# A change to a kernel

A Trainium2 kernel in raw Bass. Each change is traced through the code before it is run; then its result is given, and at the end why.

## The inputs

From the reference program:

~~~python
kernel_name = 'mk_seq_preln_d1_jaxref_r4_d938a2'
_drawn_inputs = setup_inputs
def setup_inputs(seed: int=0):
    np.random.seed(seed)
    _w = jnp.asarray
    def _L0_attn_setup():
        import jax, jax.numpy as jnp
        import numpy as np
        H = 1024
        D = H // 4
        key = jax.random.key(seed)
        k1, k2, k3, k4, k5 = jax.random.split(key, 5)
        x = jax.random.normal(k1, (4, 1024, H), dtype=jnp.float32)
        s_in = 1.0 / np.sqrt(H)
        Wqkv = jax.random.normal(k2, (H, 3 * D), dtype=jnp.float32) * s_in
        bqkv = jax.random.normal(k3, (3 * D,), dtype=jnp.float32) * 0.01
        Wo = jax.random.normal(k4, (D, H), dtype=jnp.float32) * (1.0 / np.sqrt(D))
        bo = jax.random.normal(k5, (H,), dtype=jnp.float32) * 0.01
        return {'x': x, 'Wqkv': Wqkv, 'bqkv': bqkv, 'Wo': Wo, 'bo': bo}
    _L0_attn_in = _L0_attn_setup()
    def _L0_ffn_setup():
        import jax, jax.numpy as jnp
        import numpy as np
        HID, INT, LAT, NE, K = (1024, 2048, 512, 8, 2)
        LN_EPS = 1e-05
        def _layernorm(x, gamma, beta):
            mu = jnp.mean(x, axis=-1, keepdims=True)
            var = jnp.var(x, axis=-1, keepdims=True)
            return (x - mu) * jax.lax.rsqrt(var + LN_EPS) * gamma + beta
        key = jax.random.key(seed)
        ks = jax.random.split(key, 8)
        s = lambda d: 1.0 / np.sqrt(d)
        return {'hidden_states': jax.random.normal(ks[0], (4, 512, HID), jnp.float32), 'gate_w': jax.random.normal(ks[1], (HID, NE), jnp.float32) * s(HID), 'up_w': jax.random.normal(ks[2], (HID, INT), jnp.float32) * s(HID), 'down_w': jax.random.normal(ks[3], (INT, HID), jnp.float32) * s(INT), 'fc1_w': jax.random.normal(ks[4], (HID, LAT), jnp.float32) * s(HID), 'fc2_w': jax.random.normal(ks[5], (LAT, HID), jnp.float32) * s(LAT), 'expert_w': jax.random.normal(ks[6], (LAT, LAT), jnp.float32), 'ln_gamma': jnp.ones((HID,), jnp.float32), 'ln_beta': jnp.zeros((HID,), jnp.float32)}
    _L0_ffn_in = _L0_ffn_setup()
    _d = {'L0_attn_x': _L0_attn_in['x'], 'L0_attn_Wqkv': _L0_attn_in['Wqkv'], 'L0_attn_bqkv': _L0_attn_in['bqkv'], 'L0_attn_Wo': _L0_attn_in['Wo'], 'L0_attn_bo': _L0_attn_in['bo'], 'L0_ffn_gate_w': _L0_ffn_in['gate_w'], 'L0_ffn_up_w': _L0_ffn_in['up_w'], 'L0_ffn_down_w': _L0_ffn_in['down_w'], 'L0_ffn_fc1_w': _L0_ffn_in['fc1_w'], 'L0_ffn_fc2_w': _L0_ffn_in['fc2_w'], 'L0_ffn_expert_w': _L0_ffn_in['expert_w'], 'L0_ffn_ln_gamma': _L0_ffn_in['ln_gamma'], 'L0_ffn_ln_beta': _L0_ffn_in['ln_beta']}
    _x0 = _d['L0_attn_x']
    _d['L0_attn_x'] = jax.random.normal(jax.random.fold_in(jax.random.key(seed), 1), (2, 2048, 1024), dtype=_x0.dtype)
    del _x0
    return _d
def setup_inputs(seed=0):
    import zlib
    import numpy as np
    out = dict(_drawn_inputs(seed))
    spreads = {'L0_ffn_ln_gamma': (1.0, 0.2), 'L0_ffn_ln_beta': (0.0, 0.1)}
    factors = {'L0_attn_bqkv': 4.043, 'L0_attn_bo': 5.323}
    for name, (base, spread) in spreads.items():
        noise = np.random.default_rng([zlib.crc32(name.encode()), seed]).standard_normal(out[name].shape)
        drawn = base * np.exp(spread * noise) if base else spread * noise
        out[name] = jnp.asarray(drawn.astype(out[name].dtype))
    for name, factor in factors.items():
        out[name] = (out[name] * factor).astype(out[name].dtype)
    return out
~~~

## The kernel

This version passes the check below. Parts that the changes do not touch are left out, as marked.

~~~python
from contextlib import ExitStack
import concourse.bass as bass
from concourse import mybir
ALU = mybir.AluOpType
ACT = mybir.ActivationFunctionType
AX = mybir.AxisListType
F32 = mybir.dt.float32
F32R = mybir.dt.float32r
I32 = mybir.dt.int32
H = 1024
S = 2048
NB = 2
# ... lines 13 to 16 left out
NBK = 4
PER = 140
UP = (1, 2, 6, 3, 7, 5, 4)
DOWN = [(1, 2, 6, 3, 7, 4, 5)] * 3 + [(1, 2, 6, 5, 3, 7, 4)]
LAST = NBK * PER - 10
# ... lines 22 to 31 left out
    def up(self, key):
        assert self.keys[self.n // self.parts] == key, (key, self.keys[self.n // self.parts])
        self.n += 1
        return self.sem, self.by
# ... lines 36 to 38 left out
    def up(self):
        self.n += 1
        return self.sem, 1
    def now(self):
        return self.sem, self.n
class Waits:
    def __init__(self, eng):
        self.eng, self.met = eng, {}
    def wait_ge(self, sem, value):
        if self.met.get(id(sem), 0) < value:
            self.met[id(sem)] = value
            self.eng.wait_ge(sem, value)
def prep_steps():
    rate = [0.8] + [16 / 12] * 3 + [19 / 12] * 3 + [2]
    at, due, n = {}, 0.0, 0
    for c in range(8):
        for slot in range(12):
# ... lines 56 to 61 left out
            while due >= 1:
                due -= 1
                if n < 120:
                    at[c, slot].append(n)
                    n += 1
    return at
def hop_order(n):
# ... lines 69 to 71 left out
    for s in range(70):
        if s + 3 < (60 if fin else 70):
            out.append((s, s + 3))
        if fin:
# ... lines 76 to 82 stand in the diff
            return ctx.enter_context(nc.semaphore(name))
        def ev(name, keys, by=1, parts=1):
            return Event(sem(name), keys, by, parts)
        def dma(name, keys, parts=1):
            return Event(sem(name), keys, 16, parts)
        def sb(name, shape, kb, dt=F32):
            return nc.alloc_sbuf_tensor_at(name, shape, dt, offset=BASE + int(kb * KB))
# ... lines 90 to 92 left out
        gst = sb("gst", [128, 2, 8, 8], 216)
# ... lines 94 to 96 left out
        dm1 = sb("dm1", [128, 16], 219.625)
# ... lines 98 to 100 left out
        dif1 = sb("dif1", [128, 16], 219.875)
# ... lines 102 to 152 left out
        bob = sb("bob", [128, 1024], 188)
# ... lines 154 to 161 left out
              "21": sb("hq21", [128, 10, 512], 52), "22": sb("hq22", [128, 10, 512], 72)}
        def pair(name, kb):
            return [sb(name + p, [128, 512], kb + d, F32R) for p, d in (("h", 0), ("l", 2))]
        hring = [pair(f"hr{i}", 192 + 4 * i) for i in range(3)]
# ... lines 166 to 171 stand in the diff
        oq = {n: sb(n, [128, 4, 512], kb) for n, kb in (("o11", 136), ("oe", 144), ("o21", 152), ("ox", 172))}
# ... lines 173 to 178 left out
        of = out.rearrange("b s h -> (b s) h")
# ... lines 180 to 188 left out
        PT_DVE = [(0, 1), (0, 3), (1, 0), (1, 2), (15, 0), (15, 2), (31, 0), (31, 2)]
# ... lines 190 to 201 stand in the diff
        HOPKEYS = [(n, i) for n in range(NBK) for _, i in HOPS[n]]
# ... lines 203 to 225 left out
        p_up = ev("p_up", [(n, s) for n in range(NBK) for s in range(70)])
# ... lines 227 to 236 left out
        a_wo = ev("a_wo", [0])
# ... lines 238 to 244 stand in the diff
        a_act = ev("a_act", [k for n in range(NBK) for k in acts(n)])
        a_e = ev("a_e", [(n, c) for n in range(NBK) for c in range(10)])
        a_oe = ev("a_oe", [(n, t) for n in range(NBK) for t in range(4)])
        a_mid = ev("a_mid", [(t, hh) for t in (2, 3) for hh in range(2)])
# ... lines 249 to 256 stand in the diff
        v_turn = ev("v_turn", SLABS)
        v_slab = ev("v_slab", SLAB_DVE)
        v_qk = ev("v_qk", [(c, ct) for c in range(8) for ct in (2, 3, 0, 1)])
# ... lines 260 to 266 stand in the diff
        v_sum = ev("v_sum", GS)
# ... lines 268 to 270 left out
        v_rs2 = ev("v_rs2", PAIRS)
# ... lines 272 to 278 stand in the diff
        v_x = ev("v_x", [k for k in XKEYS if k not in X_POOL])
        v_xs = ev("v_xs", [(0, *k) for k in (("T3", 0), ("T2", 0), ("T3", 1), ("T2", 1), ("T4", 0), ("T4", 1))]
                  + [(n, name, i) for n in range(1, NBK) for name in ("T3", "T2", "T4", "T1") for i in range(2)])
        v_up = ev("v_up", [k for n in range(NBK) for p in UP[1:] for c in range(10)
                           for k in ([(n, p, c, "21"), (n, p, c)] if p == 5 else [(n, p, c)])])
        v_hf = ev("v_hf", [k for n in range(NBK) for k in fins(n)])
# ... lines 285 to 291 stand in the diff
                     5: ["ox"] if fin else ["ox", "oe"]}
            return [(n, p, o, t) for p in DOWN[n][1:6 if fin else 7] for o in names[p] for t in range(4)]
# ... lines 294 to 300 left out
        g_stg = ev("g_stg", sorted([k for k in STG if k not in STG_DVE],
                                   key=lambda k: STG.index(k) - 2 * (k == ("et", 3))))
        g_slab = ev("g_slab", [k for k in SLABS if k not in SLAB_DVE])
        g_prep = ev("g_prep", [(i, k) for i in range(40) if i % 3 != 2 for k in range(3)])
        g_wo = ev("g_wo", [0])
# ... lines 306 to 312 stand in the diff
        g_hop = ev("g_hop", H_POOL)
        g_xb = ev("g_xb", [(n, t) for n in range(NBK)
# ... lines 315 to 321 stand in the diff
        d_e2 = dma("d_e2", range(4), 2)
        d_pb = [dma(f"d_pb{b}", [k for i in range(b, 40, 5) for k in ([(i, 0), (i, 1)] if i >= 20 else [(i, 1)])])
                for b in range(5)]
        d_ps = [dma(f"d_ps{b}", range(b, 40, 5)) for b in range(5)]
        d_ksp = dma("d_ksp", range(4), 2)
# ... lines 327 to 334 stand in the diff
        d_x = [dma(f"d_x{i}", range(i, 32, 2)) for i in range(2)]
        d_x1 = [dma(f"d_x1{i}", range(i, 32, 2)) for i in range(2)]
# ... lines 337 to 344 stand in the diff
                 for t in range(8)]
# ... lines 346 to 349 left out
        def prep_done(i, k=2):
# ... lines 351 to 358 stand in the diff
            return v_hop[n, i] if (n, i) in v_hop else g_hop[n, i]
        def hop_at(n, p, c):
            return hop_lo(n, 10 * DOWN[n].index(p) + c)
        def h_sum(n, name, c):
            return v_hs[n, name, c] if (n, name, c) in v_hs else g_hs[n, name, c]
        def h_fin(n, q, c):
            return v_hf[n, q, c] if (n, q, c) in v_hf else a_act[n, q, c]
# ... lines 366 to 375 left out
        def pe_slot(K):
            n, k = divmod(K, PER)
            return p_up[n, k] if k < 70 else p_dn[n, k - 70, 3]
# ... lines 379 to 405 left out
        def xop_of(n, p):
            if p in (1, 2):
# ... lines 408 to 414 stand in the diff
            fin = n == NBK - 1
# ... lines 416 to 420 left out
        def stg_parts(k):
            t = stageA[STG_BUF[STG.index(k)]]
# ... lines 423 to 444 left out
        def pt_parts(g, u):
            src = land(g)[:, :].rearrange("p (i s b) -> p s i b", i=4, b=32)[:, 4 * u:4 * u + 4]
            hi, lo = (pt[g // 2 % 2][p][:, 4 * u:4 * u + 4, 128 * (g % 2):128 * (g % 2) + 128]
                      .rearrange("p s (i b) -> p s i b", b=32) for p in range(2))
            return hi, lo, src
        def at_parts(d):
# ... lines 451 to 457 stand in the diff
        def hop_parts(n, i):
            hi, lo = hslot(n, i)
            return hi[:, :], lo[:, :], hq[h_of[DOWN[n][i // 10]]][:, i % 10, :]
        block = ctx.enter_context(nc.Block())
        @block.sync
        def _(eng):
            w = Waits(eng)
            def load_cut(dst, done, key, src, g0=0, g1=16):
                for i in range(4):
                    eng.dma_start(dst[32 * i:32 * i + 32, g0:g1, :],
                                  src[32 * g0:32 * g1, 256 * i:256 * i + 256].rearrange("(g b) h -> b g h", b=32)
                                  ).then_inc(*done.up(key))
            def load_x(c, done, g0=0, g1=16):
                eng.dma_start(XI[c % 2][:, g0:g1, :], xc[c][:, g0:g1, :]).then_inc(*done.up(c))
# ... lines 472 to 513 left out
            def qload(C):
                qc = 8 * ORDER[C // 8] + C % 8
                w.wait_ge(*d_qsp[qc // 2])
                eng.dma_start(qs[C % 2][:, :, :, :].rearrange("p l d c -> p (l d c)").bitcast(F32),
                              qd[qc].rearrange("p l d c -> p (l d c)")).then_inc(*d_q[C % 2].up(C))
# ... lines 519 to 544 left out
            def store1(C):
                for i in range(2):
                    g = 2 * C + i
                    w.wait_ge(*v_stt[C, 2 * i + 1])
                    eng.dma_start(x1d[tok(g):tok(g) + 128, :], x1t[i][:, :]).then_inc(*d_x1[i].up(g))
            def store2(C, i):
                g = 2 * C + i
                w.wait_ge(*g_x2[g])
                eng.dma_start(x2d[tok(g):tok(g) + 128, :], x2n[C][i][:, :]).then_inc(*d_x2[i].up(g))
            def load_k(kb):
                w.wait_ge(*p_s[15, kb])
                for p in range(2):
                    eng.dma_start(kT[p][:, kb, :, :].rearrange("p d c -> p (d c)").bitcast(F32),
                                  kd[p, kb]).then_inc(*d_kl[kb].up(0))
            def load_v(d):
                w.wait_ge(*p_pv[7, d])
                for p in range(2):
                    eng.dma_start(vv[p][:, d, :, :].rearrange("p k c -> p (k c)").bitcast(F32),
                                  vd[p, d].rearrange("p k c -> p (k c)")).then_inc(*d_vl[d].up(0))
# ... lines 564 to 566 left out
# ... lines 567 to 573 stand in the diff
            for c in range(8):
                b, kb = divmod(c, 4)
                for j in range(8):
# ... lines 577 to 582 left out
                    if c == 7 and j == 4:
                        for i in range(35, 40):
                            w.wait_ge(*d_ps[i % 5][i])
# ... lines 586 to 592 stand in the diff
                    w.wait_ge(*v_qk[c, 3])
                    for p in range(2):
                        eng.dma_start(kd[p, kb], kT[p][:, kb, :, :].rearrange("p d c -> p (d c)").bitcast(F32)
                                      ).then_inc(*d_ksp.up(c))
                w.wait_ge(*v_qk[c, 1])
                for c2 in range(2):
                    eng.dma_start(qd[2 * c + c2].rearrange("p l d c -> p (l d c)"),
# ... lines 600 to 605 left out
                if b == 0:
                    w.wait_ge(*v_v[c, 3])
# ... lines 608 to 622 stand in the diff
                elif p in (2, 3):
                    src = (down1[c] if c < 6 else e2d[c - 6])[:, p - 2, :]
# ... lines 625 to 633 stand in the diff
                    w.wait_ge(*d_x2[g % 2][g])
                load_cut(x2_of(n, u), d_in[u], (n, part + parts - 1), x2d[rows(n, u):rows(n, u) + 512, :],
# ... lines 636 to 638 left out
            for C in range(1, 17):
# ... lines 640 to 673 left out
                if C == 15:
                    for k in range(3):
                        fetch(k)
                if C == 16:
                    for k in range(3, 6):
                        fetch(k)
# ... lines 680 to 682 left out
            def load_x1(n, t, buf):
                r = rows(n, 0) + 128 * t
                eng.dma_start(buf[:, :], x1d[r:r + 128, :]).then_inc(*d_xr[t].up(n))
            def store_out(n, t, buf):
# ... lines 687 to 694 stand in the diff
                    turnover(PER * n + s)
                    if n == 0:
# ... lines 697 to 709 left out
                        if s == 12:
                            w.wait_ge(*v_tp[31, 3])
                            eng.dma_start(gam[:, :], gamma.partition_broadcast(128)).then_inc(*d_gb.up(0))
                        if s == 16:
                            eng.dma_start(bet[:, :], beta.partition_broadcast(128)).then_inc(*d_gb.up(1))
# ... lines 715 to 730 left out
                for s in range(60 if fin else 70):
                    turnover(PER * n + 70 + s)
                    if not fin:
                        if s < 4:
                            w.wait_ge(*p_up[n, 69])
# ... lines 736 to 739 left out
                        if s in (40, 45):
# ... lines 741 to 743 left out
                            else:
                                w.wait_ge(*p_up[0, 59])
# ... lines 746 to 749 left out
                    elif s < 4:
                        t = 4 + s
                        w.wait_ge(*p_up[n, 59])
# ... lines 753 to 765 left out
            for t, hh in ((7, 0), (7, 1), (6, 0), (6, 1)):
                r, cols = rows(n, 0) + 128 * t, slice(512 * hh, 512 * hh + 512)
                w.wait_ge(*v_last[t, hh])
                eng.dma_start(of[r:r + 128, cols], xrl[t][:, cols]).then_inc(*d_out[t].up((n, hh)))
# ... lines 770 to 774 left out
        def _(eng):
            w = Waits(eng)
            def stage_hi(k):
                hi, _, src = stg_parts(k)
                w.wait_ge(*d_st[STG_BUF[STG.index(k)]][k])
                eng.copy(hi, src).then_inc(*a_stg.up(k))
# ... lines 781 to 784 left out
            def e2_store(lt):
                for hh in range(2):
                    w.wait_ge(*a_e2[lt, hh])
                for hh in range(2):
                    eng.dma_start(e2d[lt, :, hh, :], e2s[lt][:, 512 * hh:512 * hh + 512]).then_inc(*d_e2.up(lt))
            def slab_hi(c, j):
                hi, _, src = slab_parts(j)
# ... lines 792 to 794 left out
                eng.copy(hi, src).then_inc(*a_slab.up((c, j)))
# ... lines 796 to 805 left out
            def pt_hi(g):
                for u in range(4):
                    hi, _, src = pt_parts(g, u)
# ... lines 809 to 812 left out
                    eng.copy(hi, src).then_inc(*a_pt.up((g, u)))
            def at_hi(C, d):
                hi, _, src = at_parts(d)
# ... lines 816 to 819 left out
# ... lines 820 to 835 stand in the diff
                w.wait_ge(*x_from(n, p, j))
                eng.copy(hi, src).then_inc(*a_x.up((n, p, j)))
            def hop_hi(n, i):
                hi, _, src = hop_parts(n, i)
                p, c = DOWN[n][i // 10], i % 10
                w.wait_ge(*h_from(n, p, c))
                if n == NBK - 1 and i >= 60:
                    w.wait_ge(*hop_at(n, 5 if i < 63 else 3 if i < 68 else 7, 9))
                elif i >= 3:
                    w.wait_ge(*p_dn[n, i - 3, 3])
                elif n:
                    w.wait_ge(*p_up[n, 59])
                else:
# ... lines 849 to 856 stand in the diff
                p, c = UP[(s - 1) // 10], (s - 1) % 10
# ... lines 858 to 885 left out
            for c in range(8):
# ... lines 887 to 903 left out
                for ct in (2, 3, 0, 1):
                    hi, _, src = qk_parts(c, ct)
# ... lines 906 to 912 left out
                    eng.activation(hi, src, ACT.Identity, bias=bias[:, ct:ct + 1], scale=1.0).then_inc(*a_qk.up((c, ct)))
                for t in range(4):
# ... lines 915 to 917 left out
                    hi, _, src = v_parts(c, t)
# ... lines 919 to 923 left out
                    eng.copy(hi, src).then_inc(*a_v.up((c, t)))
# ... lines 925 to 927 left out
            for C in range(1, 16):
# ... lines 929 to 935 left out
                else:
                    exps(even)
                    pt_hi(even - 1)
                    if C == 1:
                        w.wait_ge(*d_wo[0])
# ... lines 941 to 956 left out
            for n in range(NBK):
                fin = n == NBK - 1
                for s in range(70):
                    turnover(PER * n + s)
                    squared(n, s)
                    if s < 10:
                        w.wait_ge(*p_up[n, s])
# ... lines 964 to 982 left out
                    if 31 <= s < 35:
                        w.wait_ge(*p_up[n, 29])
                        x_hi(n, 7, s - 31)
                    if 40 <= s < 44:
                        w.wait_ge(*p_up[n, 39])
                        x_hi(n, 5, s - 40)
                    if 50 <= s < 54:
                        w.wait_ge(*p_up[n, 49])
# ... lines 991 to 993 left out
                for s in range(60 if fin else 70):
# ... lines 995 to 1005 left out
                    if not fin:
                        if s in (51, 53, 55, 57):
                            for c in (8, 9):
                                w.wait_ge(*hop_at(n, 7, c))
                            x_hi(n + 1, 1, (s - 51) // 2)
                        if s in (60, 62, 64, 66):
                            for c in (8, 9):
                                w.wait_ge(*hop_at(n, 4, c))
# ... lines 1014 to 1030 left out
        def _(eng):
# ... lines 1032 to 1035 left out
            def low(parts, ready, done):
                hi, lo, src = parts
                w.wait_ge(*ready)
                eng.tensor_tensor(lo, src, hi.bitcast(F32), ALU.subtract).then_inc(*done)
            def rsqrt(step, v, y, t, last, done):
# ... lines 1041 to 1048 left out
                if step % 3 == 0:
                    return chain(eng.scalar_tensor_tensor(t, t, -0.5, v, ALU.mult, ALU.mult))
                ins = eng.scalar_tensor_tensor(y, t, 1.5, y, ALU.add, ALU.mult)
                if step < 10:
                    return chain(ins)
                ins.then_inc(*done)
# ... lines 1055 to 1059 left out
            def aggr1(c, last, g0, g1):
                w.wait_ge(*last)
# ... lines 1062 to 1068 stand in the diff
                w.wait_ge(*p_stat[c, "a"])
# ... lines 1070 to 1073 left out
                chain(eng.tensor_tensor(difp, mv1[:, :, 0], pv[:, :, 0], ALU.subtract))
                chain(eng.tensor_tensor(dif1[:, :], mv1[:, :, 0], pv[:, :, 0], ALU.subtract))
# ... lines 1076 to 1082 stand in the diff
                w.wait_ge(*v_mean1[0])
# ... lines 1084 to 1087 left out
                last = chain(eng.tensor_scalar(rst1[:, :].bitcast(I32), tmpp.bitcast(I32), -1, 0x5F3759DF, ALU.mult,
                                               ALU.add))
                for step in range(3):
                    w.wait_ge(*last)
                    last = chain(eng.tensor_tensor(tmpp, varp, rst1[:, :], ALU.mult))
                    w.wait_ge(*last)
                    last = chain(eng.scalar_tensor_tensor(tmpp, tmpp, -0.5, rst1[:, :], ALU.mult, ALU.mult))
# ... lines 1095 to 1099 left out
            def nbias1(c):
                w.wait_ge(*v_rst[c])
                eng.scalar_tensor_tensor(nb1[:, :], ps[:, 6, 0:32].rearrange("p (a b) -> p a b", b=2)[:, :, 0], -1.0,
                                         rst1[:, :], ALU.mult, ALU.mult).then_inc(*v_nb.up(c))
# ... lines 1104 to 1150 left out
            def neg_max(g):
# ... lines 1152 to 1156 left out
                eng.tensor_scalar(nm[:, 0:1], nm[:, 4:5], -1.0 / 16, None, ALU.mult).then_inc(*v_nm.up(g))
# ... lines 1158 to 1178 left out
            def residual(C, u):
# ... lines 1180 to 1187 left out
                eng.scalar_tensor_tensor(x1t[i][:, cols], ps[:, wo_bank(C, u), :], rinv[:, g % 8:g % 8 + 1],
                                         xt[i][:, cols], ALU.mult, ALU.add).then_inc(*v_stt.up((C, u)))
# ... lines 1190 to 1290 left out
            def up_evac(n, s):
# ... lines 1292 to 1294 left out
                w.wait_ge(*p_up[n, s])
                if p == 2:
# ... lines 1297 to 1300 left out
                    if n:
                        w.wait_ge(*v_up[n, 2, c])
                        eng.scalar_tensor_tensor(h["11"], h["11"], 0.0, h["11"], ALU.max, ALU.mult
                                                 ).then_inc(*v_hf.up((n, "11", c)))
# ... lines 1305 to 1313 left out
                elif p == 5:
# ... lines 1315 to 1320 left out
                    if c < 6:
                        w.wait_ge(*v_up[n, 5, c, "21"])
                        eng.scalar_tensor_tensor(h["21"], h["21"], 0.0, h["21"], ALU.max, ALU.mult
                                                 ).then_inc(*v_hf.up((n, "21", c)))
                    else:
                        w.wait_ge(*v_up[n, 5, c])
                        w.wait_ge(*v_sbc[n, 1])
                        eng.tensor_tensor(h["22"], h["22"], sbc[:, 1, :], ALU.mult).then_inc(*v_hf.up((n, "22", c)))
                elif p == 4:
# ... lines 1330 to 1332 left out
                    if c < 6:
                        eng.scalar_tensor_tensor(h["12"], h["12"], 0.0, h["12"], ALU.max, ALU.mult
                                                 ).then_inc(*v_hf.up((n, "12", c)))
                    else:
                        w.wait_ge(*v_sbc[n, 0])
                        eng.tensor_tensor(h["12"], h["12"], sbc[:, 0, :], ALU.mult).then_inc(*v_hf.up((n, "12", c)))
            def h_add(n, name, c):
# ... lines 1340 to 1343 left out
                elif name == "S2":
                    w.wait_ge(*h_sum(n, "S1", c))
                    w.wait_ge(*h_fin(n, "11", c))
                    w.wait_ge(*hop_at(n, 1, c))
                elif name == "S4":
                    w.wait_ge(*h_fin(n, "12", c))
                    w.wait_ge(*h_sum(n, "S2", c))
                    w.wait_ge(*hop_at(n, 2, c))
                else:
                    w.wait_ge(*h_fin(n, "22", c))
                    w.wait_ge(*h_sum(n, "S2", c))
                    w.wait_ge(*hop_at(n, 6, c))
                    w.wait_ge(*h_sum(n, "S4", c))
                eng.tensor_tensor(hq[o][:, c, :], hq[a][:, c, :], hq[b][:, c, :], op).then_inc(*v_hs.up((n, name, c)))
# ... lines 1358 to 1367 stand in the diff
                if hh:
# ... lines 1369 to 1374 left out
            def down_sum(n, p, o, x, op, *ready):
                i = DOWN[n].index(p)
# ... lines 1377 to 1470 left out
            for c in range(8):
                for j in range(8):
# ... lines 1473 to 1490 left out
                    elif c < 7:
# ... lines 1492 to 1501 left out
                        if j == 7:
# ... lines 1503 to 1512 stand in the diff
                        eng.tensor_copy(bvb[:, d, :], bias[:, 4 + d:5 + d].to_broadcast([128, 128])).then_inc(*v_bvb.up(0))
                for ct in (2, 3, 0, 1):
                    hi, lo, src = qk_parts(c, ct)
                    w.wait_ge(*a_qk[c, ct])
                    eng.scalar_tensor_tensor(lo, src, bias[:, ct:ct + 1], hi.bitcast(F32), ALU.add, ALU.subtract
                                             ).then_inc(*v_qk.up((c, ct)))
                for t in range(4):
                    low(v_parts(c, t), a_v[c, t], v_v.up((c, t)))
# ... lines 1521 to 1548 left out
# ... lines 1549 to 1557 stand in the diff
# ... lines 1558 to 1628 left out
# ... lines 1629 to 1635 stand in the diff
# ... lines 1636 to 1641 left out
                        if s in (10, 11):
                            w.wait_ge(*p_up[0, 9])
# ... lines 1644 to 1679 left out
# ... lines 1680 to 1686 stand in the diff
# ... lines 1687 to 1760 left out
        def _(eng):
            w = Waits(eng)
            def low(parts, ready, done):
                hi, lo, src = parts
                w.wait_ge(*ready)
                eng.tensor_tensor(lo, src, hi.bitcast(F32), ALU.subtract).then_inc(*done)
# ... lines 1767 to 1793 left out
            def pt_low(g, *us):
                for u in us:
                    low(pt_parts(g, u), a_pt[g, u], g_pt.up((g, u)))
            def norm2(C, i):
# ... lines 1798 to 1806 left out
                eng.tensor_scalar(x2n[C][i][:, :], x1t[i][:, :], nm2[:, i:i + 1], rst2[:, i:i + 1], ALU.add, ALU.mult
                                  ).then_inc(*g_x2.up(g))
# ... lines 1809 to 1815 stand in the diff
                                          ).then_inc(*g_xadd.up(2 * C + i))
# ... lines 1817 to 1825 stand in the diff
                o, a, b, op = h_sums[name]
                if name == "S2":
                    w.wait_ge(*h_sum(n, "S1", c))
                    w.wait_ge(*h_fin(n, "11", c))
                    w.wait_ge(*hop_at(n, 1, c))
                elif name == "S4":
                    w.wait_ge(*h_fin(n, "12", c))
                    w.wait_ge(*h_sum(n, "S2", c))
                    w.wait_ge(*hop_at(n, 2, c))
                else:
                    w.wait_ge(*h_fin(n, "22", c))
                    w.wait_ge(*h_sum(n, "S2", c))
                    w.wait_ge(*hop_at(n, 6, c))
# ... lines 1839 to 1966 left out
        def _(eng):
# ... lines 1968 to 1972 left out
            def e2_part(k, lt, hh):
# ... lines 1974 to 1976 left out
# ... lines 1977 to 1983 stand in the diff
                    w.wait_ge(*(v_nb if c < 3 else v_rst)[c - 1])
# ... lines 1985 to 1991 stand in the diff
# ... lines 1992 to 2083 left out
                            s_unit(t, u)
# ... lines 2085 to 2091 stand in the diff
                    w.wait_ge(*v_stt[C - 1, d if C in (6, 14) else 3 * d])
# ... lines 2093 to 2101 left out
            def wo_half(C, u, d):
                i, hh = divmod(u, 2)
# ... lines 2104 to 2131 left out
            def up_mm(n, s):
# ... lines 2133 to 2139 stand in the diff
                    w.wait_ge(*(a_exp[31, s] if s < 2 else v_stt[14, s] if s < 4 else v_stt[15, (0, 1, 3)[s - 4]]))
# ... lines 2141 to 2144 left out
                for j in range(4):
                    w.wait_ge(*x_lo(n, p, j))
                    ins = mm3(ps[:, bank, :], wv[0][:, j, :], wv[1][:, j, :], hi[:, j, :], lo[:, j, :], j == 0, j == 3)
                ins.then_inc(*p_up.up((n, s)))
# ... lines 2149 to 2154 left out
            def folded_bias():
                w.wait_ge(*d_wo[0])
# ... lines 2157 to 2194 left out
            pv(15, 1)
# ... lines 2196 to 2202 stand in the diff
                    w.wait_ge(*v_m8[n, 0])
# ... lines 2204 to 2206 left out
                for k, src in enumerate((xq[1, 1], xq[0, 1]) if u else (xq[0, 0], xq[1, 0])):
                    for j in range(4):
                        ins = eng.matmul(ps[32 * j:32 * j + 8, 7, :], gst[:, u, 4 * k + j, :], src[:, j, :],
# ... lines 2210 to 2215 left out
            def down_freed(n, i, t):
                if i >= 2:
                    p = DOWN[n][i - 2]
# ... lines 2219 to 2226 left out
            def down_mm(n, s, ts):
# ... lines 2228 to 2234 stand in the diff
                        w.wait_ge(*down_freed(n, i, t))
# ... lines 2236 to 2252 left out
def kernel(**inputs):
# ... lines 2254 to 2263 left out
    up = interleave(_np.concatenate([v["L0_ffn_up_w"], v["L0_ffn_fc1_w"]], axis=1))
# ... lines 2265 to 2284 left out
    for name, a in lay.items():
        a = _np.ascontiguousarray(a)
        arrays[f"in_{name}_dram"] = a
        args.append(nc.dram_tensor(f"in_{name}_dram", a.shape, _mybir.dt.from_np(a.dtype), kind="ExternalInput").ap())
# ... lines 2289 to 2295 stand in the diff
    r = _run(nc, [arrays], core_ids=[0])
    return r.results[0]["out_0_dram"]
~~~

## The check

Each version is built for the chip and then run in the instruction-level simulator with its race detector on. The run must end, and the outputs must be finite and agree with the reference within bounds. A version can fail by a data race, a semaphore race, a deadlock, NaN or inf, wrong values, a read of memory that it has not written, or a refusal by the build. The simulator fills memory that was never written with NaN and refuses most reads of bytes that still belong to an earlier tile.

## Change 1, to the kernel above

~~~diff
--- before.py
+++ after.py
@@ -76,7 +76,7 @@
             out += [(s, 60 + i) for i in range(10) if late[i] == s]
     return out
 def layer(nc, x, xc, wqkv, bqkv, wo, bo, gate, upw, down0, down1, expt, fc2, gamma, beta, quad_c,
-          x1d, x2d, qd, kd, vd, e2d, ups, downs, out):
+          x1d, x2d, qd, kd, vd, e2d, ups, downs, wsp, out):
     ctx = ExitStack()
     with ctx:
         def sem(name):
@@ -166,6 +166,10 @@
         wring = [pair(f"wr{i}", kb) for i, kb in enumerate((180, 184, 128))]
         wlast = [pair(f"wz{i}", kb) for i, kb in enumerate((20, 24, 28, 112, 116, 120, 124, 188, 52, 56))]
         hlast = [pair(f"hz{i}", kb) for i, kb in enumerate((60, 64, 68, 32, 36, 40, 44, 48, 92, 96))]
+        wboth = [sb(f"wb{i}", [128, 1024], kb) for i, kb in enumerate((180, 184, 128))]
+        wring4 = [pair("wr3", 208), wring[2], wring[0], wring[1]]
+        wboth4 = [sb("wb3", [128, 1024], 208), wboth[2], wboth[0], wboth[1]]
+        wlastb = [sb(f"wzb{i}", [128, 1024], kb) for i, kb in enumerate((20, 24, 28, 112, 116, 120, 124, 188, 52, 56))]
         stageF = [sb(f"stf{i}", [128, 512], 208 + 2 * i) for i in range(3)]
         gam = sb("gam", [128, 1024], 132)
         bet = sb("bet", [128, 1024], 160)
@@ -190,12 +194,9 @@
         GS = range(32)
         PAIRS = range(16)
         QUARTERS = range(4)
-        TURN = {K: [K + 3] for K in range(LAST - 3)}
+        LATE = {}
         for i, s in enumerate((31, 33, 35, 37, 39, 41, 43, 45, 47, 49)):
-            TURN.setdefault(LAST - 60 + s, []).append(LAST + i)
-        WSEQ = [0, 1, 2] + [k for K in sorted(TURN) for k in TURN[K]]
-        WAT = {K: i for i, K in enumerate(WSEQ)}
-        W_DVE = [K for K in WSEQ if K >= LAST and K % 2]
+            LATE.setdefault(LAST - 60 + s, []).append(LAST + i)
         XKEYS = [(n, p, j) for n in range(NBK) for p in UP for j in range(4)]
         X_POOL = [k for k in XKEYS if k[0] == 0 and k[1] != 4]
         HOPS = [hop_order(n) for n in range(NBK)]
@@ -238,7 +239,7 @@
         a_exp = ev("a_exp", [(g, kb) for g in GS for kb in QUARTERS])
         a_pt = ev("a_pt", [(g, u) for g in GS for u in QUARTERS])
         a_at = ev("a_at", [(C, d) for C in PAIRS for d in range(2)])
-        a_w = ev("a_w", WSEQ)
+        a_w = ev("a_w", range(PER))
         a_x = ev("a_x", XKEYS)
         a_hop = ev("a_hop", HOPKEYS)
         a_relu = Chain(sem("a_relu"))
@@ -249,8 +250,7 @@
         a_fin = ev("a_fin", [(t, hh) for t in (2, 3) for hh in range(2)])
         v_chain = Chain(sem("v_chain"))
         v_stg = ev("v_stg", STG_DVE)
-        v_agg = ev("v_agg", range(8))
-        v_dm = ev("v_dm", range(8))
+        v_mom = ev("v_mom", [(c, of) for c in range(8) for of in ("means", "deviation")])
         v_rst = ev("v_rst", range(8))
         v_nb = ev("v_nb", [0, 1])
         v_norm = ev("v_norm", range(8))
@@ -260,7 +260,7 @@
         v_v = ev("v_v", [(c, t) for c in range(8) for t in range(4)])
         v_prep = ev("v_prep", [(i, k) for i in range(2, 40, 3) for k in range(3)])
         v_bvb = ev("v_bvb", [0], 1, 2)
-        v_bob = ev("v_bob", [0])
+        v_once = ev("v_once", ["gate", "bob"])
         v_mx = ev("v_mx", [(g, kb) for g in GS for kb in QUARTERS])
         v_nm = ev("v_nm", GS)
         v_tp = ev("v_tp", [(g, kb) for g in GS for kb in QUARTERS])
@@ -272,7 +272,6 @@
         v_at = ev("v_at", [(C, d) for C in PAIRS for d in range(2)])
         v_pt = ev("v_pt", PT_DVE)
         v_t2 = ev("v_t2", [(n, u, j) for n in range(NBK) for u in range(2) for j in range(8)])
-        v_g = ev("v_g", [0])
         v_lt = ev("v_lt", [(n, u) for n in range(NBK) for u in range(2)])
         v_m8 = ev("v_m8", [(n, u) for n in range(NBK) for u in range(2)])
         v_sbc = ev("v_sbc", [(n, u) for n in range(NBK) for u in range(2)])
@@ -285,7 +284,6 @@
         v_hs = ev("v_hs", [k for n in range(NBK) for k in [(n, "S1", c) for c in range(10)]
                            + [(n, *k) for s in range(70) for k in H_SUMS[n, s] if n == NBK - 1]])
         v_hop = ev("v_hop", [k for k in HOPKEYS if k not in H_POOL])
-        v_w = ev("v_w", W_DVE)
         def sums_of(n):
             fin = n == NBK - 1
             names = {2: ["o11"], 6: ["oe"], 3: ["o21" if fin else "ox"], 7: ["oe", "ox"] if fin else ["oe"], 4: ["o21"],
@@ -306,7 +304,7 @@
         g_xadd = ev("g_xadd", GS, 1, 2)
         g_pt = ev("g_pt", [(g, u) for g in GS for u in QUARTERS if (g, u) not in PT_DVE])
         g_x2 = ev("g_x2", GS)
-        g_w = ev("g_w", [K for K in WSEQ if K not in W_DVE])
+        g_w = ev("g_w", range(PER))
         g_x = ev("g_x", X_POOL)
         g_xs = ev("g_xs", [(0, "T1", i) for i in range(2)])
         g_hs = ev("g_hs", [(n, *k) for n in range(NBK - 1) for s in range(70) for k in H_SUMS[n, s]])
@@ -315,7 +313,7 @@
                            for t in (range(8) if n < NBK - 1 else (4, 5, 6, 7, 2, 3, 0, 1))])
         g_mid = ev("g_mid", [(t, hh) for t in (2, 3) for hh in range(2)])
         g_fin = ev("g_fin", [(t, hh) for t in (2, 3) for hh in range(2)])
-        d_cst = dma("d_cst", [0], 2)
+        d_cst = dma("d_cst", [0], 3)
         d_xh = dma("d_xh", [0])
         d_xi = [dma(f"d_xi{i}", [c for c in range(8) if c % 2 == i]) for i in range(2)]
         d_st = [dma(f"d_st{i}", [k for k, b in zip(STG, STG_BUF) if b == i]) for i in range(8)]
@@ -327,8 +325,7 @@
         d_vsp = dma("d_vsp", range(4), 2)
         d_qsp = dma("d_qsp", range(8), 2)
         d_q = [dma(f"d_q{i}", range(i, 16, 2)) for i in range(2)]
-        d_bo = dma("d_bo", [0])
-        d_wo = dma("d_wo", [0])
+        d_wo = dma("d_wo", [0], 2)
         d_sh = [dma(f"d_sh{h}", ks, 4) for h, ks in enumerate((range(31), (1, 17), (31,)))]
         d_kl = [dma(f"d_kl{kb}", [0], 2) for kb in range(4)]
         d_vl = [dma(f"d_vl{d}", [0], 2) for d in range(2)]
@@ -337,8 +334,9 @@
         d_x2 = [dma(f"d_x2{i}", range(i, 32, 2)) for i in range(2)]
         d_in = [dma(f"d_in{u}", [(0, 1), (0, 3)] * (u == 0) + [(n, k) for n in range(1 - u, NBK) for k in range(4)], 4)
                 for u in range(2)]
-        d_sf = [dma(f"d_sf{i}", WSEQ[i::3]) for i in range(3)]
-        d_gate = dma("d_gate", [0])
+        d_sf = [dma(f"d_sf{i}", [K for K in range(LAST) if K % (3 if K < PER else 4) == i]) for i in range(4)]
+        d_ws = [dma(f"d_ws{i}", range(i, PER, 3)) for i in range(3)]
+        d_wz = dma("d_wz", [0], 10)
         d_gb = dma("d_gb", [0, 1])
         d_xr = [dma(f"d_xr{t}", range(NBK)) for t in range(8)]
         d_out = [dma(f"d_out{t}", list(range(NBK - 1)) + [(NBK - 1, hh) for hh in range(2 if t > 5 else 1)])
@@ -351,8 +349,8 @@
             return v_prep[i, k] if i % 3 == 2 else g_prep[i, k]
         def pt_lo(g, u):
             return v_pt[g, u] if (g, u) in v_pt else g_pt[g, u]
-        def w_lo(K):
-            return v_w[K] if K in v_w else g_w[K]
+        def w_ready(K):
+            return g_w[K] if K < PER else d_sf[K % 4][K] if K < LAST else d_wz[0]
         def x_lo(n, p, j):
             return v_x[n, p, j] if (n, p, j) in v_x else g_x[n, p, j]
         def hop_lo(n, i):
@@ -408,7 +406,7 @@
                 return xop_next[p] if n else xop_first[n, p]
             return xopA if p in (6, 7, 4) else xopB if n else xopC
         def w_of(K):
-            return wlast[K - LAST] if K >= LAST else wring[K % 3]
+            return wlast[K - LAST] if K >= LAST else wring4[K % 4] if K >= PER else wring[K % 3]
         def hslot(n, i):
             return hlast[i - 60] if n == NBK - 1 and i >= 60 else hring[(70 * n + i) % 3]
         def o_of(n, t, hh):
@@ -451,7 +449,7 @@
             return aT[0][:, d, :], aT[1][:, d, :], ps[:, 6 + d, 0:256]
         def w_parts(K):
             hi, lo = w_of(K)
-            return hi[:, :], lo[:, :], stageF[WAT[K] % 3][:, :]
+            return hi[:, :], lo[:, :], stageF[K % 3][:, :]
         def x_parts(n, p, j):
             hi, lo = xop_of(n, p)
             return hi[:, j, :], lo[:, j, :], xq[x_at[p]][:, j, :]
@@ -567,7 +565,7 @@
             eng.dma_start(quad[:, :], quad_c).then_inc(*d_cst.up(0))
             load_x(0, d_xi[0], 8, 16)
             eng.dma_start(bias[:, :], bqkv).then_inc(*d_cst.up(0))
-            eng.dma_start(gst[:, 0, :, :], gate).then_inc(*d_gate.up(0))
+            eng.dma_start(gst[:, 0, :, :], gate).then_inc(*d_cst.up(0))
             for k in STG[6:15]:
                 load_stage(k)
             load_x(1, d_xi[1])
@@ -586,7 +584,7 @@
                         w.wait_ge(*slab_lo(7, 4))
                         qload(0)
                         qload(1)
-                        eng.dma_start(bob[:, :], bo.partition_broadcast(128)).then_inc(*d_bo.up(0))
+                        eng.dma_start(bob[:, :], bo.partition_broadcast(128)).then_inc(*d_wo.up(0))
                         w.wait_ge(*v_turn[6, 7])
                         eng.dma_start(wos[:, :, :], wo).then_inc(*d_wo.up(0))
                 if b == 0:
@@ -608,15 +606,13 @@
                     for p in range(2):
                         eng.dma_start(vd[p].rearrange("d p k c -> p d k c")[:, :, 4 * kb:4 * kb + 4, :],
                                       vv[p][:, :, 4 * kb:4 * kb + 4, :].bitcast(F32)).then_inc(*d_vsp.up(c))
-            def fetch(i):
-                if i >= len(WSEQ):
+            def fetch(K):
+                if K >= PER:
                     return
-                K = WSEQ[i]
-                n, k = divmod(K, PER)
-                p, c = (UP if k < 70 else DOWN[n])[k % 70 // 10], k % 10
-                if k < 70 and p in (1, 2, 4):
+                p, c = (UP if K < 70 else DOWN[0])[K % 70 // 10], K % 10
+                if K < 70 and p in (1, 2, 4):
                     src = upw[c][:, {1: 0, 2: 1, 4: 3}[p], :]
-                elif k < 70:
+                elif K < 70:
                     src = ups[c][:, {7: 0, 3: 1, 5: 2, 6: 3}[p], :]
                 elif p == 1:
                     src = down0[c][:, 0, :]
@@ -625,9 +621,32 @@
                 else:
                     src = downs[c][:, {5: 0, 7: 1, 4: 2, 6: 3}[p], :]
                 w.wait_ge(*pt_lo(30, 3))
-                if i >= 3:
-                    w.wait_ge(*w_lo(WSEQ[i - 3]))
-                eng.dma_start(stageF[i % 3][:, :], src).then_inc(*d_sf[i % 3].up(K))
+                if K >= 3:
+                    w.wait_ge(*g_w[K - 3])
+                eng.dma_start(stageF[K % 3][:, :], src).then_inc(*d_sf[K % 3].up(K))
+            def keep(K):
+                w.wait_ge(*g_w[K])
+                eng.dma_start(wsp[K], wboth[K % 3][:, :]).then_inc(*d_ws[K % 3].up(K))
+            def fetch_split(K):
+                n, k = divmod(K, PER)
+                kept = k if k < 70 else 70 + 10 * DOWN[0].index(DOWN[n][k % 70 // 10]) + k % 10
+                w.wait_ge(*d_ws[kept % 3][kept])
+                if K == PER:
+                    w.wait_ge(*g_w[PER - 1])
+                elif K < PER + 4:
+                    w.wait_ge(*pe_slot(K - 4))
+                    w.wait_ge(*d_ws[(K - 4) % 3][K - 4])
+                elif K < LAST:
+                    w.wait_ge(*pe_slot(K - 4))
+                elif K < LAST + 8:
+                    w.wait_ge(*p_up[NBK - 1, 69])
+                    w.wait_ge(*v_hf[NBK - 1, "12", 9])
+                else:
+                    w.wait_ge(*hop_at(NBK - 1, 5, 9))
+                if K < LAST:
+                    eng.dma_start(wboth4[K % 4][:, :], wsp[kept]).then_inc(*d_sf[K % 4].up(K))
+                else:
+                    eng.dma_start(wlastb[K - LAST][:, :], wsp[kept]).then_inc(*d_wz.up(0))
             def load_x2(n, u, part, parts=1):
                 for k in range(part, part + parts):
                     g = 8 * n + 4 * u + k
@@ -687,8 +706,15 @@
                 r = rows(n, 0) + 128 * t
                 eng.dma_start(of[r:r + 128, :], buf[:, :]).then_inc(*d_out[t].up((n, 0) if n == NBK - 1 else n))
             def turnover(K):
-                for k in TURN.get(K, ()):
-                    fetch(WAT[k] + 3)
+                if K + 3 < PER:
+                    fetch(K + 6)
+                    keep(K + 3)
+                if PER <= K + 4 < LAST:
+                    fetch_split(K + 4)
+                for k in LATE.get(K, ()):
+                    fetch_split(k)
+            for K in range(3):
+                keep(K)
             for n in range(NBK):
                 fin = n == NBK - 1
                 for s in range(70):
@@ -820,16 +846,12 @@
                 eng.copy(hi, src).then_inc(*a_at.up((C, d)))
             def w_hi(K):
                 hi, _, src = w_parts(K)
-                w.wait_ge(*d_sf[WAT[K] % 3][K])
+                w.wait_ge(*d_sf[K % 3][K])
                 if K < 3:
                     w.wait_ge(*d_sh[2][31])
-                elif K < LAST:
+                else:
                     w.wait_ge(*pe_slot(K - 3))
-                elif K < LAST + 8:
-                    w.wait_ge(*p_up[NBK - 1, 69])
-                    w.wait_ge(*v_hf[NBK - 1, "12", 9])
-                else:
-                    w.wait_ge(*hop_at(NBK - 1, 5, 9))
+                    w.wait_ge(*d_ws[(K - 3) % 3][K - 3])
                 eng.copy(hi, src).then_inc(*a_w.up(K))
             def x_hi(n, p, j):
                 hi, _, src = x_parts(n, p, j)
@@ -849,8 +871,8 @@
                     w.wait_ge(*v_t2[0, 0, 7])
                 eng.copy(hi, src).then_inc(*a_hop.up((n, i)))
             def turnover(K):
-                for k in TURN.get(K, ()):
-                    w_hi(k)
+                if K + 3 < PER:
+                    w_hi(K + 3)
             def squared(n, s):
                 if s == 0:
                     return
@@ -1062,7 +1084,7 @@
                 for g in range(g0, g1):
                     ins = eng.bn_aggr(mv1[:, g, :], st1[:, g, :])
                     if g == 15:
-                        ins.then_inc(*v_agg.up(c))
+                        ins.then_inc(*v_mom.up((c, "means")))
             varp, tmpp, difp = (ps[:, 6, 64 + 16 * i:80 + 16 * i] for i in range(3))
             def diff1(c):
                 pv = ps[:, 6, 0:32].rearrange("p (a b) -> p a b", b=2)
@@ -1076,7 +1098,7 @@
                 chain(eng.tensor_scalar(nmean1[:, :], pv[:, :, 0], -1.0, None, ALU.mult))
                 v_mean1[0] = chain(eng.tensor_scalar(var1[:, :], pv[:, :, 1], EPS, None, ALU.add))
                 w.wait_ge(*v_mean1[0])
-                eng.tensor_tensor(dm1[:, :], difp, dif1[:, :], ALU.mult).then_inc(*v_dm.up(c))
+                eng.tensor_tensor(dm1[:, :], difp, dif1[:, :], ALU.mult).then_inc(*v_mom.up((c, "deviation")))
             v_mean1 = [None]
             def rstd1(c):
                 w.wait_ge(*p_stat[c, "b"])
@@ -1358,10 +1380,6 @@
             def hop_low(n, i):
                 if (n, i) in v_hop:
                     low(hop_parts(n, i), a_hop[n, i], v_hop.up((n, i)))
-            def w_low(K):
-                for k in TURN.get(K, ()):
-                    if k in v_w:
-                        low(w_parts(k), a_w[k], v_w.up(k))
             st3_at = {}
             def stats3(n, t, hh):
                 p, o = (2, "o11") if t < 4 else (4, "o21")
@@ -1503,10 +1521,10 @@
                             norm1(c + 1, range(8, 16))
                     prep(c, j)
                     if c == 1 and j == 5:
-                        w.wait_ge(*d_gate[0])
+                        w.wait_ge(*d_cst[0])
                         eng.tensor_tensor(gst[:, 1, 0:4, :], gst[:, 0, 0:4, :], gst[:, 0, 4:8, :], ALU.add)
                         eng.tensor_scalar(gst[:, 1, 4:8, :], gst[:, 0, 0:4, :], -1.0, None, ALU.mult
-                                          ).then_inc(*v_g.up(0))
+                                          ).then_inc(*v_once.up("gate"))
                 if c == 0:
                     w.wait_ge(*d_cst[0])
                     for d in range(2):
@@ -1549,9 +1567,9 @@
             for u in (1, 3):
                 pt_low(0, u)
             w.wait_ge(*p_bob[0])
-            w.wait_ge(*d_bo[0])
+            w.wait_ge(*d_wo[0])
             eng.tensor_tensor(bob[:, :], ps[:, 6:8, :].rearrange("p a b -> p (a b)"), bob[:, :], ALU.add
-                              ).then_inc(*v_bob.up(0))
+                              ).then_inc(*v_once.up("bob"))
             for u in (0, 2):
                 pt_low(1, u)
             turns(2)
@@ -1629,7 +1647,6 @@
             for n in range(NBK):
                 fin = n == NBK - 1
                 for s in range(70):
-                    w_low(PER * n + s)
                     if s >= 10:
                         up_evac(n, s)
                     if n == 0:
@@ -1680,7 +1697,6 @@
                     if s >= 67:
                         hop_low(n, s - 67)
                 for s in range(60 if fin else 70):
-                    w_low(PER * n + 70 + s)
                     if s % 10 == 9:
                         down_evac(n, DOWN[n][s // 10])
                     for at, i in HOPS[n]:
@@ -1809,7 +1825,7 @@
             def xadd(C, *rows_of):
                 for i in rows_of or range(2):
                     w.wait_ge(*d_x[i][2 * C + i])
-                    w.wait_ge(*v_bob[0])
+                    w.wait_ge(*v_once["bob"])
                     for hh in range(2):
                         cols = slice(512 * hh, 512 * hh + 512)
                         eng.tensor_tensor(xt[i][:, cols], xt[i][:, cols], bob[:, cols], ALU.add
@@ -1817,9 +1833,8 @@
             def w_low(K):
                 low(w_parts(K), a_w[K], g_w.up(K))
             def turnover(K):
-                for k in TURN.get(K, ()):
-                    if k in g_w:
-                        w_low(k)
+                if K + 3 < PER:
+                    w_low(K + 3)
             def x_low(n, p, j):
                 low(x_parts(n, p, j), a_x[n, p, j], g_x.up((n, p, j)))
             def h_add(n, name, c):
@@ -1977,7 +1992,7 @@
                 if k == 3:
                     ins.then_inc(*p_e2.up((lt, hh)))
             def combine1a(c):
-                w.wait_ge(*v_agg[c])
+                w.wait_ge(*v_mom[c, "means"])
                 w.wait_ge(*d_cst[0])
                 if c:
                     w.wait_ge(*a_e2[3, 1])
@@ -1985,7 +2000,7 @@
                 eng.matmul(ps[:, 6, 0:32], quad[:, :], mv1[:, :, :].rearrange("p a b -> p (a b)"), start=True, stop=True
                            ).then_inc(*p_stat.up((c, "a")))
             def combine1b(c):
-                w.wait_ge(*v_dm[c])
+                w.wait_ge(*v_mom[c, "deviation"])
                 eng.matmul(ps[:, 6, 32:48], quad[:, :], dm1[:, :], start=True, stop=True).then_inc(*p_stat.up((c, "b")))
             for a, b, ready in ((eth, f2h, a_stg["f2", 0, 0]), (etl, f2h, stg_lo(("et", 0))),
                                 (eth, f2l, stg_lo(("f2", 0, 0)))):
@@ -2085,7 +2100,7 @@
             def pv(C, d):
                 src = pt[C % 2]
                 if C == 0:
-                    w.wait_ge(*v_bob[0])
+                    w.wait_ge(*v_once["bob"])
                 elif C == 15:
                     w.wait_ge(*v_at[C - 1, d])
                 else:
@@ -2133,7 +2148,7 @@
                 bank, p = up_bank(n, s), UP[s // 10]
                 wv = [a[:, :].rearrange("p (j c) -> p j c", j=4) for a in w_of(PER * n + s)]
                 hi, lo = xop_of(n, p)
-                w.wait_ge(*w_lo(PER * n + s))
+                w.wait_ge(*w_ready(PER * n + s))
                 if s >= 7:
                     w.wait_ge(*up_freed(n, s - 7))
                 elif n == 0:
@@ -2196,7 +2211,7 @@
             outputs(15)
             up_mm(0, 0)
             def gate_shares(n, u):
-                w.wait_ge(*v_g[0])
+                w.wait_ge(*v_once["gate"])
                 if u:
                     for j in range(4):
                         w.wait_ge(*x_lo(n, 7, j))
@@ -2228,7 +2243,7 @@
                 i, c = divmod(s, 10)
                 hh, hl = hslot(n, s)
                 ah, al = w_of(PER * n + 70 + s)
-                w.wait_ge(*w_lo(PER * n + 70 + s))
+                w.wait_ge(*w_ready(PER * n + 70 + s))
                 w.wait_ge(*hop_lo(n, s))
                 for t in ts:
                     if c == 0:
@@ -2289,7 +2304,7 @@
     f32 = _mybir.dt.float32
     for name, shape in (("x1d", (4096, 1024)), ("x2d", (4096, 1024)), ("qd", (16, 128, 2, 2, 256)),
                         ("kd", (2, 4, 128, 1024)), ("vd", (2, 2, 128, 16, 128)), ("e2d", (4, 128, 2, 512)),
-                        ("ups", (10, 128, 4, 512)), ("downs", (10, 128, 4, 512))):
+                        ("ups", (10, 128, 4, 512)), ("downs", (10, 128, 4, 512)), ("wsp", (PER, 128, 1024))):
         args.append(nc.dram_tensor(name, shape, f32, kind="Internal").ap())
     args.append(nc.dram_tensor("out_0_dram", v["L0_attn_x"].shape, f32, kind="ExternalOutput").ap())
     layer(nc, *args)
~~~

### Trace

1. The hunks in order:
   - `layer` gains `wsp`.
   - New SBUF aliases: `wboth` (180, 184, 128), `wring4`/`wboth4` (adding 208) and `wlastb`.
   - `TURN`, `WSEQ`, `WAT` and `W_DVE` go, and `LATE` keeps the ten last weights.
   - `a_w` and `g_w` shrink to `range(PER)`, and `v_w` goes.
   - `v_agg`/`v_dm` become `v_mom`, and `v_bob`/`v_g` become `v_once`.
   - `d_cst` takes 3 parts and replaces `d_gate`. `d_wo` takes 2 parts and replaces `d_bo`.
   - `d_sf` has four semaphores. `d_ws` (3) and `d_wz` (10 parts) are new.
   - `w_lo` becomes `w_ready`, and `w_of` and `w_parts` use new rings.
   - SP gains `keep` and `fetch_split`. The `w_hi` and `w_low` turnovers stop at K = 139.
   - The DVE `w_low` calls go.
   - Waits are renamed on DVE, Pool and PE.
   - The DRAM tensor `wsp` (140, 128, 1024) is added.

2. Aliases. `pair` puts h at kb and l at kb+2, each 512×4 = 2 KiB. `wboth[i]` is 4 KiB at the same kb, so columns 0–511 are hi and 512–1023 are lo. `wring4 = [wr3, wring[2], wring[0], wring[1]]` matches `wboth4` entry by entry, and `wlastb` repeats the kb list of `wlast`. `wr3` covers 208–212, which is `stf0` and `stf1`. `gst` at 216 is untouched. Both names give the same bytes.

3. Is `wsp` in the right argument place? The loop appends it after `downs` and before `out`, and the signature has `downs, wsp, out`. `PER` is module level. This closes.

4. First phase, K = 0..139.
   - At `turnover(0)` SP runs `fetch(6)`, which waits `g_w[3]`, then `keep(3)`.
   - ACT's `w_hi(3)` waits `d_sf[0][3]`, `pe_slot(0)` and `d_ws[0][0]`. `keep(0)` is issued in `for K in range(3): keep(K)` before the loop, and waits only for `g_w[0]`, which `fetch(3)` already awaited at C == 16.
   - In general `w_hi(K+3)` needs `keep(K)`, issued at SP's turnover K−3. No cycle appears.
   - At K = 133, `fetch(139)` and `keep(136)`. At K = 136, `fetch(142)` returns and `keep(139)` runs. All 140 are kept, in key order.

5. Can the DMA of `keep` race a rewrite of its slot? ACT's hi write of K+3 waits `d_ws[K%3][K]`. Pool's lo write waits `a_w[K+3]`, so it follows as well. `keep(K)` waits `g_w[K]`, and Pool waited for `a_w[K]` first, so both halves are complete. Successive increments of one `d_ws` semaphore: `keep(K+3)` waits for `g_w[K+3]`, which follows the wait on `d_ws` for K. Two DMAs never share it in flight. The Trainium skill's page on DMA warns against exactly that sharing, and here it is avoided.

6. The changeover.
   - K = 140 goes to slot 0 at 208, over `stf0` and `stf1`. Their last readers are 138 (138%3 = 0) and 139 (139%3 = 1). `w.wait_ge(*g_w[PER - 1])` covers Pool's reads of both, and ACT's through `a_w`.
   - K = 141 goes to `wring[2]`, last used by 137 (137%3 = 2). K = 142 goes to `wring[0]`, last 138. K = 143 goes to `wring[1]`, last 139. Each waits `pe_slot(K-4)` and `d_ws` of K−4, precisely those users.
   - K = 144 returns to slot 0 and waits `pe_slot(140)`. This closes.

7. `d_sf` order. Semaphore 0 has keys …, 138, 140, 144; 1 has …, 139, 141; 2 has …, 137, 142; 3 has 143, 147, …. SP issues in this order. DMA 140 is issued after `g_w[139]`, so 137 to 139 were consumed. Later K+4 is issued after `pe_slot(K)`, and PE waited for `d_sf` of K before that matmul. No wait can be met by a foreign increment.

8. Are the DRAM reads ordered after their writes? `fetch_split` waits `d_ws[kept % 3][kept]`. K = 140 gives kept 0, value 16. The wait for a small value is safe because each semaphore's writes were one at a time. For the down half, k%70//10 picks p in `DOWN[n]` and `DOWN[0].index` finds its place. In n = 3, k = 100..109 is p = 5, index 6, kept 130..139. K = 550 has p = 4, index 5, kept 120. `fetch` for K < 140 depended on p and c only, so the values are equal for every n.

9. The late weights. `LATE` keys run from 521 to 539. Eight wait for `p_up[3, 69]` and `v_hf[3, "12", 9]`, and two (at 52 and 56, inside `hq21`) for `hop_at(3, 5, 9)`, as `w_hi` did. The writer moves from ACT to DMA, so ACT's own program order is lost. Does SP still follow ACT's older reads? `fetch_split(525)` in turnover 521 waits for `pe_slot(521)`, a down matmul whose hop ACT made after its up-phase work. For `hq21`, the low of hop 39 waits for `a_hop`, which counts all earlier ACT hops. No conflicting access shows in the printed lines.

10. `d_wz[0]` is 160, so PE's first late matmul needs all ten loads, the last one issued at turnover 539. If PE reached 550 before step 49 it would hang. The order of PE's final loop is left out. `p_dn` and `pe_slot` through 545 are used as a sequence, and SP's loop covers 60 steps before the end, so no cycle is shown.

11. SP blocking. `turnover(K)` now waits for `pe_slot(K)`. Before, it waited for `w_lo(K+3)`, which followed a_w[K+3] and therefore `pe_slot(K)`. PE progress required is the same. What is dropped is SP's knowledge of ACT's and Pool's positions in later blocks. The printed reload waits, such as `p_up[n, 69]`, `p_up[0, 59]` and `p_up[n, 59]`, are explicit. The omitted ones cannot be judged.

12. Hops for n ≥ 1 on ACT do not lean on the removed `w_hi` waits: `hop_hi` has `p_dn[n, i - 3, 3]`, `p_up[n, 59]` or, for n = 3 and i ≥ 60, `hop_at`, and `x_hi` has its own `p_up` waits for p = 7, 5 and 4 and `hop_at` waits for p = 1 and 2. Pool's `h_add` names its `hop_at`, `h_fin` and `h_sum`. This closes for the printed ones.

13. Merged events. In `v_mom` the means of c, then the deviation of c, are raised by DVE. `diff1(c)` needs the stat built from the means and must finish before the normalisation, so they alternate as keyed. `v_once`: gate at c = 1, j = 5, and bob in the later attention phase. `d_cst` counts quad, bias and gate to 48. `d_wo` counts bo and wo to 32. DVE's wait for both follows `p_bob[0]`, and `folded_bias` already waits `d_wo[0]`, so no new cycle.

14. Semaphores: five removed (`v_agg`/`v_dm` merged, `v_g`/`v_bob` merged, `v_w`, `d_bo`, `d_gate`); five added (one `d_sf`, three `d_ws`, `d_wz`). Net 0 against the 256 the Trainium skill's overview states.

15. Operand legality: float32r tiles receive bits by a DMA through a float32 name. The bits stored were already written as float32r, and `load_k` moves `kT` with `.bitcast(F32)` in the same manner. No dtype cast occurs, so the HWDGE queue is legal. `wr3` has no writer under its own name, only under `wb3`. The bytes are the same, and a builder objection by name is the remaining unknown.

16. Weighing: no certain fault was found. The riskiest new access is the load of K = 140 over `stf0`/`stf1`, closed by `w.wait_ge(*g_w[PER - 1])`. Next is the late DMA writes, closed by `p_up[3, 69]`, `v_hf` and `pe_slot(521)`. A lost implicit order in omitted lines would be a data race. The forecast is that the version passes.

Verdict before the run: it passes the check (chance of passing: 77 in 100).

### Result

The version read memory that it had not written, or went out of bounds.

~~~text
RuntimeError: Attempt to read data for sbuf tensor wb0_217 (id: 174) accessed memory that's potentially conflicting with
  - wr0h_171 (line 89, 
~~~

## Trying a fix

The message, cut off inside its list of writers, says that a read through `wb0` (`wb0_217`, id 174) met bytes that `wr0h_171` owns; line 89 is named for the latter. ACT writes the hi half of K = 0 through `wr0h`, and Pool writes the lo half through `wr0l`. Then `keep(0)` stores `wboth[0][:, :]`. The address is 180 for both, but the tensor differs, so the read is refused. The change's `wboth` alias set this off. The slip recurs in reverse: `fetch_split` writes `wb3`, `wb2`, `wb0`, `wb1` and every `wzb`, while PE reads the `wr` and `wz` names. A repair can give each slot one tensor for all writers and readers. Slicing the halves from it mends both directions, keeps one DMA per weight, and leaves every semaphore count alone.

~~~diff
--- before.py
+++ after.py
@@ -164,11 +164,14 @@
             return [sb(name + p, [128, 512], kb + d, F32R) for p, d in (("h", 0), ("l", 2))]
         hring = [pair(f"hr{i}", 192 + 4 * i) for i in range(3)]
-        wring = [pair(f"wr{i}", kb) for i, kb in enumerate((180, 184, 128))]
-        wlast = [pair(f"wz{i}", kb) for i, kb in enumerate((20, 24, 28, 112, 116, 120, 124, 188, 52, 56))]
+        def halves(t):
+            return [t[:, 0:512], t[:, 512:1024]]
         hlast = [pair(f"hz{i}", kb) for i, kb in enumerate((60, 64, 68, 32, 36, 40, 44, 48, 92, 96))]
-        wboth = [sb(f"wb{i}", [128, 1024], kb) for i, kb in enumerate((180, 184, 128))]
-        wring4 = [pair("wr3", 208), wring[2], wring[0], wring[1]]
-        wboth4 = [sb("wb3", [128, 1024], 208), wboth[2], wboth[0], wboth[1]]
-        wlastb = [sb(f"wzb{i}", [128, 1024], kb) for i, kb in enumerate((20, 24, 28, 112, 116, 120, 124, 188, 52, 56))]
+        wboth = [sb(f"wb{i}", [128, 1024], kb, F32R) for i, kb in enumerate((180, 184, 128))]
+        wring = [halves(t) for t in wboth]
+        wboth4 = [sb("wb3", [128, 1024], 208, F32R), wboth[2], wboth[0], wboth[1]]
+        wring4 = [halves(t) for t in wboth4]
+        wlastb = [sb(f"wzb{i}", [128, 1024], kb, F32R)
+                  for i, kb in enumerate((20, 24, 28, 112, 116, 120, 124, 188, 52, 56))]
+        wlast = [halves(t) for t in wlastb]
         stageF = [sb(f"stf{i}", [128, 512], 208 + 2 * i) for i in range(3)]
         gam = sb("gam", [128, 1024], 132)
@@ -627,5 +630,5 @@
             def keep(K):
                 w.wait_ge(*g_w[K])
-                eng.dma_start(wsp[K], wboth[K % 3][:, :]).then_inc(*d_ws[K % 3].up(K))
+                eng.dma_start(wsp[K], wboth[K % 3][:, :].bitcast(F32)).then_inc(*d_ws[K % 3].up(K))
             def fetch_split(K):
                 n, k = divmod(K, PER)
@@ -645,7 +648,7 @@
                     w.wait_ge(*hop_at(NBK - 1, 5, 9))
                 if K < LAST:
-                    eng.dma_start(wboth4[K % 4][:, :], wsp[kept]).then_inc(*d_sf[K % 4].up(K))
+                    eng.dma_start(wboth4[K % 4][:, :].bitcast(F32), wsp[kept]).then_inc(*d_sf[K % 4].up(K))
                 else:
-                    eng.dma_start(wlastb[K - LAST][:, :], wsp[kept]).then_inc(*d_wz.up(0))
+                    eng.dma_start(wlastb[K - LAST][:, :].bitcast(F32), wsp[kept]).then_inc(*d_wz.up(0))
             def load_x2(n, u, part, parts=1):
                 for k in range(part, part + parts):
~~~

Every weight slot is now written and read through one float32r tensor, and the DMAs view it with `.bitcast(F32)`, as `load_k` does. Addresses, sizes and counts stay as they were. The halves are access patterns instead of tensors, and `hi[:, :]` slices them again, as `pv[:, :, 0]` does elsewhere. The new risk is a left-out line that needs a tensor there. The first stop also hid everything after `keep(0)`: the late DMA writes over older tenants could still race. Passing is the likelier outcome. Chance of passing: 77 in 100.

The patched version passed the check.

The run bears out the cause: with the halves sliced from one tensor and viewed through `.bitcast(F32)`, no refusal and no race was left. It does not test the `fetch_split` hunks apart from `keep`, and the patched version was not run on a chip. The patch only quiets the check: it changes the tensor through which each slot is named, and it leaves the addresses, the transfers, the counts and the waits as they were. It keeps the stored splits, and the printed lines show no further place to mend.

## Why change 1 failed

The rule that decides the case is printed with the check: most reads of bytes that still belong to an earlier tile are refused. Ownership goes with the tensor that wrote the bytes, so equal addresses and completed waits do not transfer it. Before the change, ACT, Pool and PE all reached a weight slot through the same pair from `w_of`, and no DMA moved a split weight.

A chip sees addresses only, and `w.wait_ge(*g_w[K])` completes both halves before the store.

On a chip. Only the checker objects to this; by the code and the pages no harm to the result on a chip follows (not run).

The trace in hindsight. Step 15 went wrong, after step 2 had closed on "Both names give the same bytes". Step 15 cited `load_k` as moving `kT` "in the same manner", but that DMA uses the very tensor `kT`, only bitcast. `wboth` was a second allocation over the bytes of `wring`, so the precedent did not apply. The step then noticed that `wr3` has no writer under its own name, and left "a builder objection by name" as an unknown. The stated check already settled it, and the objector is the simulator.

Asking who writes `wb0` before `keep(0)` gives nobody: its first writer would be the load through `wboth4[2]`, at K = 142. The trace asked that of `wr3` alone, though `wb0` is met first.

The deciding recounts of steps 3, 7 and 14 hold. The possible hang that step 10 raised on `d_wz[0]` is also in the patched version, which passed.

To carry over. When a change adds a second allocation over live bytes, check for every read that the bytes were last written through that same tensor. Equal addresses and complete waits do not satisfy this checker, while one tensor with sliced or bitcast views does.
